# A change to a kernel

A Trainium2 kernel in Tile. Each change is traced through the code before it is run; then its result is given, and at the end why.

## The inputs

The reference program's inputs, by name, type and shape:

~~~text
L0_attn_hidden_states: float32 [8, 512, 256]
L0_attn_Wq: float32 [256, 256]
L0_attn_Wk: float32 [256, 256]
L0_attn_Wv: float32 [256, 256]
L0_attn_Wb: float32 [4, 256]
L0_attn_conv_q: float32 [256, 4]
L0_attn_conv_k: float32 [256, 4]
L0_attn_conv_v: float32 [256, 4]
L0_attn_fir_s: float32 [4, 64, 3]
L0_attn_fir_m: float32 [4, 64, 15]
L0_attn_fir_l: float32 [4, 64, 63]
L0_attn_gate_w: float32 [4, 5, 256]
L0_attn_gate_b: float32 [4, 5]
L0_attn_log_temp: float32 [4, 1]
L0_attn_eps_param: float32 [4, 1]
L0_attn_norm_w: float32 [64]
L0_attn_Wo: float32 [256, 256]
L0_ffn_weight: float32 [256, 256]
L0_ffn_aux_weight1: float32 [256, 256]
L0_ffn_aux_weight2: float32 [256, 256]
L0_ffn_bias: float32 [256]
L1_attn_Wq: float32 [256, 1024]
L1_attn_bq: float32 [1024]
L1_attn_Wkv: float32 [256, 256]
L1_attn_bkv: float32 [256]
L1_attn_Wo: float32 [1024, 256]
L1_ffn_Wr: float32 [48, 256]
L1_ffn_W1: float32 [48, 4, 256, 256]
L1_ffn_b1: float32 [48, 4, 256]
L1_ffn_W2: float32 [48, 4, 256, 64]
L1_ffn_b2: float32 [48, 4, 64]
L2_attn_Wq: float32 [256, 256]
L2_attn_Wk: float32 [256, 256]
L2_attn_Wv: float32 [256, 256]
L2_attn_Wo: float32 [256, 256]
L2_attn_q_scale: float32 [16]
L2_attn_k_scale: float32 [16]
L2_ffn_w_gate: int32 [768, 256]
L2_ffn_w_up: int32 [768, 256]
L2_ffn_w_down: int32 [256, 768]
L3_attn_W_in: float32 [1024, 256]
L3_attn_W_conv: float32 [512, 1, 4]
L3_attn_b_conv: float32 [512]
L3_attn_W_xproj: float32 [48, 512]
L3_attn_W_dt: float32 [512, 16]
L3_attn_b_dt: float32 [512]
L3_attn_A_log: float32 [512, 16]
L3_attn_D: float32 [512]
L3_attn_W_out: float32 [256, 512]
L3_ffn_w_router: float32 [256, 8]
L3_ffn_w1: float32 [8, 256, 512]
L3_ffn_w3: float32 [8, 256, 512]
L3_ffn_w2: float32 [8, 512, 256]
L3_ffn_ws1: float32 [256, 512]
L3_ffn_ws3: float32 [256, 512]
L3_ffn_ws2: float32 [512, 256]
~~~

## The kernel

This version passes the check below. Parts that the changes do not touch are left out, as marked.

~~~python
import math
from contextlib import ExitStack
from itertools import chain
import concourse.bass as bass
import concourse.tile as tile
from concourse import mybir
from concourse._compat import with_exitstack
F32 = mybir.dt.float32
I32 = mybir.dt.int32
U32 = mybir.dt.uint32
U8 = mybir.dt.uint8
AF = mybir.ActivationFunctionType
ALU = mybir.AluOpType
AX = mybir.AxisListType
PSUM = bass.MemoryType.PSUM
DRAM = bass.MemoryType.DRAM
P = 128
NB = 8
L = 512
NT = 4
D = 256
# ... lines 22 to 33 left out
class Kern:
# ... lines 35 to 46 left out
        self.up = self.C[:, C_UP:C_UP + 128]
# ... lines 48 to 64 left out
    def rsqrt(self, v, n, tag, pool=None):
# ... lines 66 to 70 left out
        nc.vector.tensor_scalar(yi, yi, -1.0, float(0x5F3759DF), ALU.mult, ALU.add)
# ... lines 72 to 100 left out
    def norm(self, b, pool):
# ... lines 102 to 105 left out
        for n in range(NT):
            nc.vector.tensor_scalar(
                xn[:, n, :], x[:, n, :], mv[:, n, 0:1], r[:, n:n + 1], ALU.subtract, ALU.mult)
# ... lines 109 to 132 left out
    def add_norm(self, b, ys, pool, tag="yn"):
        nc = self.nc
        mv, r = self.stats(ys, "on")
# ... lines 136 to 138 left out
        for n in range(NT):
            nc.scalar.activation(
                t[:, n, :], ys[n], AF.Identity, bias=nb[:, n:n + 1], scale=r[:, n:n + 1])
        nc.gpsimd.tensor_tensor(self.X[b], self.X[b], t, ALU.add)
    def project_out(self, b, chunks, psum, ptag, pool, tag="yn"):
        nc = self.nc
        ys = []
        for half in range(2):
            ps = psum.tile([P, 2, D], F32, tag=ptag, name=f"py{b}_{half}")
            for j in range(2):
                n = 2 * half + j
# ... lines 150 to 153 left out
                ys.append(ps[:, j, :])
        self.add_norm(b, ys, pool, tag)
# ... lines 156 to 211 left out
def l0_attn(K):
# ... lines 213 to 218 left out
    with ExitStack() as es:
        def pool(stack, name, bufs, **kw):
            return stack.enter_context(tc.tile_pool(name="l0" + name, bufs=bufs, **kw))
        dr = pool(es, "dr", 1, space=DRAM)
        cst, pin = pool(es, "c", 1), pool(es, "in", 1)
        def dram(name, *shape):
            return dr.tile(list(shape), F32, name="l0" + name)
        fd = dram("fd", G * 24, 192)
        rows_d = dram("rows", NB * J, 32 * 64)
# ... lines 228 to 234 left out
        def window(t, offset, *ap):
            a = t[0:1, 0:1]
            return bass.AP(tensor=a.tensor, offset=a.offset + offset, ap=[list(x) for x in ap])
# ... lines 238 to 246 left out
        for r in range(2):
            half = slice(64 * r, 64 * r + 64)
            for c in range(4):
                nc.vector.memset(sel[half, c, 24 + 2 * c + r:25 + 2 * c + r], 1.0)
# ... lines 251 to 257 left out
        def inverse(g):
# ... lines 259 to 286 left out
            nc.gpsimd.affine_select(
                out=T, in_=T, compare_op=ALU.is_gt, fill=0.0, base=0,
                pattern=[[1, 64], [-1, 64]], channel_multiplier=0)
# ... lines 290 to 315 left out
        with ExitStack() as e1:
# ... lines 317 to 319 left out
            with ExitStack() as ef:
                p1, p2, p3 = pool(ef, "a", 1), pool(ef, "b", 2), pool(ef, "d", 3)
                pmm = pool(ef, "pm", 6, space=PSUM)
                prw = pool(ef, "pr", 2, space=PSUM)
                wp = p1.tile([P, 2, 576], F32, tag="S", name="wp")
# ... lines 325 to 333 left out
                def front(b):
# ... lines 335 to 343 left out
                    for j, (col, dst) in enumerate(
                            ((A_K, kT), (A_Q, qT), (A_V, vT[:, :, 64:64 + L]))):
                        for c in range(2):
# ... lines 347 to 353 left out
                            acc = p2.tile([P, L], F32, tag="cacc", name=f"ca{b}_{j}_{c}")
                            nc.scalar.mul(acc, ps, cw[:, 3:4])
                            for s in range(1, 4):
                                nc.vector.scalar_tensor_tensor(
                                    acc[:, s:], ps[:, :L - s], cw[:, 3 - s:4 - s], acc[:, s:],
                                    ALU.mult, ALU.add)
                            nc.scalar.activation(dst[:, c, :], acc, AF.Silu)
# ... lines 361 to 389 left out
                    S = p1.tile([P, NT, H, P], F32, tag="S", name=f"S{b}")
# ... lines 391 to 401 left out
                    for r in range(2):
                        half = slice(64 * r, 64 * r + 64)
                        nc.sync.dma_start(
                            out=window(s_d, (b * 32 + r * 16) * 4096,
                                       (64, 64), (4096, NT * H), (1, 64)),
                            in_=S[half, :, :, half].rearrange("p n h t -> p (n h) t"))
# ... lines 408 to 419 left out
            with ExitStack() as ef:
                p1, p2 = pool(ef, "fa", 1), pool(ef, "fb", 2)
                pmm = pool(ef, "pf", 6, space=PSUM)
                NB_T = 3
                toep = []
                for i in range(NB_T):
# ... lines 426 to 430 left out
                    toep.append(t)
# ... lines 432 to 450 left out
                def gates(h):
# ... lines 452 to 457 left out
                    nc.vector.tensor_tensor(
                        gz[:, h], gz[:, h], gm[:, h, None, :].to_broadcast([P, 5, 64]),
                        ALU.subtract)
# ... lines 461 to 497 left out
                def filters(g):
                    h = g // 8
                    pr = p2.tile([P, 4, 4, 64], F32, tag="pr", name=f"pr{g}")
                    for half in range(2):
                        ps = pmm.tile([P, 2, 4, 64], F32, tag="fir", name=f"pf{g}_{half}")
                        for m in range(2):
                            for r in range(2):
                                c = 4 * r + 2 * half + m
# ... lines 506 to 510 left out
                        nc.vector.tensor_tensor(
                            pr[:, 2 * half:2 * half + 2], ps[:, :, :, ::-1],
# ... lines 513 to 515 left out
                    s1 = p1.tile([P, 4, 2, 64], F32, tag="s1", name=f"s1_{g}")
                    nc.vector.tensor_tensor(s1, pr[:, :, 0:2, :], pr[:, :, 2:4, :], ALU.add)
                    s2 = p2.tile([P, 4, 64], F32, tag="s2", name=f"s2_{g}")
                    nc.vector.tensor_tensor(s2, s1[:, :, 0, :], s1[:, :, 1, :], ALU.add)
# ... lines 520 to 542 left out
        for i in range(3):
            t = p1.tile([P, NT, H, P], F32, name=f"TT{i}")
            nc.gpsimd.memset(t[64:128, :, :, 0:64], 0.0)
            TTs.append(t)
        QPs, Us = [], []
        for i in range(2):
            t = p1.tile([P, 2, 2, 2, P], F32, name=f"QP{i}")
            nc.gpsimd.memset(t, 0.0)
            QPs.append(t)
            t = p1.tile([P, 2, H, 64], F32, name=f"U{i}")
            nc.gpsimd.memset(t, 0.0)
            Us.append(t)
        states = []
        for i in range(4):
            t = p1.tile([P, 2, P], F32, name=f"state{i}")
            nc.gpsimd.memset(t, 0.0)
            states.append(t)
        def loads(b):
            TT = TTs[b % 3]
            TS = p2.tile([P, NT, H, 64], F32, tag="TS", name=f"TS{b}")
            nc.gpsimd.memset(TT[0:64, :, :, 64:128], 0.0)
            for r in range(2):
                half = slice(64 * r, 64 * r + 64)
                nc.sync.dma_start(
                    out=TT[half, :, :, half].rearrange("p n h t -> p (n h) t"),
# ... lines 568 to 591 left out
            return TT, TS, qT, kT, V, F
        def back(b, TT, TS, qT, kT, V, F):
            for m in range(2):
                ns = slice(2 * m, 2 * m + 2)
                ps = pmm.tile([64, 2, H, 64], F32, tag="mm", name=f"pU{b}_{m}")
                for n in range(2):
                    for h in range(H):
                        nc.tensor.matmul(
                            ps[:, n, h, :], lhsT=TS[:, 2 * m + n, h, :],
                            rhs=TT[:, 2 * m + n, h, 64:128], start=True, stop=True)
# ... lines 602 to 609 left out
                nc.scalar.mul(TT[0:64, ns, :, 64:128], ps, -1.0)
                yield
            O = p1.tile([P, NT, H, 64], F32, tag="O", name=f"O{b}", bufs=2)
            os_ = p2.tile([P, NT, H], F32, tag="os", name=f"os{b}")
            S = None
            for n in range(NT):
                u_ = f"{b}_{n}"
                tok = slice(n * P, (n + 1) * P)
                if n % 2 == 0:
                    QP = QPs[b % 2]
                    for r in range(2):
                        half = slice(64 * r, 64 * r + 64)
                        nc.scalar.copy(
                            QP[half, :, :, r, :],
                            qT[half, :, n * P:(n + 2) * P].rearrange("p c (m t) -> p c m t", m=2))
# ... lines 625 to 643 left out
                if n > 0:
# ... lines 645 to 649 left out
                    R = p2.tile([P, D], F32, tag="R", name="R" + u_)
                    nc.vector.tensor_tensor(R, V[:, n], pr, ALU.subtract)
                yield
                pu = pseq.tile([P, H, 64], F32, tag="seq", name="pu" + u_)
                for h in range(H):
                    nc.tensor.matmul(
                        pu[:, h, :], lhsT=TT[:, n, h, :], rhs=R[:, 64 * h:64 * h + 64],
# ... lines 657 to 661 left out
                if n < NT - 1:
# ... lines 663 to 668 left out
                    for r in range(2):
                        half = slice(64 * r, 64 * r + 64)
                        if n == 0:
                            nc.vector.tensor_copy(Sn[half, :, half], pS[half, :, half])
                        else:
                            nc.vector.tensor_tensor(
                                Sn[half, :, half], S[half, :, half], pS[half, :, half], ALU.add)
# ... lines 676 to 708 left out
        while live:
# ... lines 710 to 716 left out
            if begun < NB and len(live) < 2 and steps >= 8:
                live.append(back(begun, *ahead[begun]))
# ... lines 719 to 725 left out
def l0_ffn(K):
# ... lines 727 to 730 left out
    with tc.tile_pool(name="f0c", bufs=1) as cst, tc.tile_pool(name="f0", bufs=3) as sb, \
# ... lines 732 to 742 left out
        for b in range(NB):
            xT = K.norm_T(b, sb, ps4, "mm")
            y = sb.tile([P, NT, D], F32, tag="y", name=f"y{b}")
            for half in range(2):
                ps = ps4.tile([P, 2, D], F32, tag="py", name=f"py{b}_{half}")
                for j in range(2):
                    n = 2 * half + j
# ... lines 750 to 755 left out
                nc.scalar.activation(y[:, 2 * half:2 * half + 2, :], ps, AF.Tanh)
            K.add_norm(b, [y[:, n, :] for n in range(NT)], sb)
def l1_attn(K):
# ... lines 759 to 765 left out
    with ExitStack() as es:
        def pool(name, bufs, **kw):
            return es.enter_context(tc.tile_pool(name="l1" + name, bufs=bufs, **kw))
        cst, sb, s1 = pool("c", 1), pool("a", 2), pool("b", 1)
# ... lines 770 to 781 left out
        def front(b):
            xT = K.norm_T(b, s1, pmm, "mm")
# ... lines 784 to 808 left out
            ps = pS.tile([P, L], F32, tag="S", name="S" + uid)
# ... lines 810 to 837 left out
        def finish(b):
            K.project_out(b, [(OT[b][:, h, :], wo[:, h, :]) for h in range(H)], pmm, "mm", s1)
        def behind(b, h, qt, p):
            if qt == 0:
                if h == 0:
                    OT[b] = s1.tile([P, H, L], F32, tag="OT", name=f"OT{b}")
# ... lines 844 to 852 left out
        for b in range(NB):
            for h in range(H):
                if b and h == 1 + (b < 7):
                    ch.logits(b - 1, s1, pmm, "mm")
# ... lines 857 to 860 left out
                for qt in range(NT):
                    late.append((b, h, qt, scores(b, h, qt)))
# ... lines 863 to 874 left out
class Choice:
    E, NL, K = 48, 10, 128
    GROUPS = ((0, 1), (2, 3), (4, 5), (6,), (7,))
    def __init__(self, K):
        nc, tc = K.nc, K.tc
        self.kern, self.es = K, ExitStack()
        def pool(name, bufs, **kw):
            return self.es.enter_context(tc.tile_pool(name="ch" + name, bufs=bufs, **kw))
        E, NL, k = self.E, self.NL, self.K
        dr, cst, self.sb, self.s1 = pool("d", 1, space=DRAM), pool("c", 1), pool("s", 2), pool("o", 1)
        self.cst = cst
        self.xn_d = dr.tile([NB * L, D], F32, name="xn_d")
        self.out_d = K.dram.tile([NB * L, D], F32, name="out_d")
        self.tab_d = dr.tile([E * NL * k, 2], F32, name="tab_d")
        zero = cst.tile([P, D], F32, name="zero")
        nc.vector.memset(zero, 0.0)
        nc.scalar.dma_start(
            out=self.out_d.rearrange("(n p) d -> p n d", p=P),
            in_=zero[:, None, :].to_broadcast([P, NB * NT, D]))
# ... lines 894 to 898 left out
        for g, seqs in enumerate(self.GROUPS):
            for h in range(2):
                t = seqs[h] * L if len(seqs) == 2 else seqs[0] * L + h * (L // 2)
                nc.gpsimd.memset(self.first[64 * h:64 * h + 64, g:g + 1], float(t))
# ... lines 903 to 905 left out
        self.R = None
# ... lines 907 to 926 left out
    def lists(self, g):
# ... lines 928 to 930 left out
        c = self.s1.tile([P, L], F32, tag="lg1", name=f"lga{g}")[:, 0:n]
        val = self.sb.tile([P, k], F32, tag="val", name=f"val{g}")
        idx = self.sb.tile([P, k], U32, tag="idx", name=f"idx{g}")
# ... lines 934 to 954 left out
    def merge(self, g):
# ... lines 956 to 963 left out
        two = [self.s1.tile([E, 4 * k], F32, tag=f"mg{j}", name=f"mg{g}_{j}")[:, 0:n]
               for j in range(2)]
        R = self.sb.tile([E, 3, k], F32, tag="R", name=f"R{g}")
# ... lines 967 to 974 left out
    def slots(self, cst, sb, psum, ptag):
        K, nc = self.kern, self.kern.nc
        E, NL, k = self.E, self.NL, self.K
        R = self.M[:, 0, :]
# ... lines 979 to 982 left out
        nc.scalar.activation(ex, R, AF.Exp, bias=nm, accum_out=sm)
# ... lines 984 to 993 left out
        for op in (ALU.is_gt, ALU.is_ge):
# ... lines 995 to 998 left out
            cnt.append(c)
        gt, eq = cnt
        nc.vector.tensor_tensor(eq, eq, gt, ALU.subtract)
# ... lines 1002 to 1007 left out
        nc.vector.tensor_tensor_scan(cum, one, eq, 0.0, ALU.mult, ALU.add)
        left = cst.tile([E, 1], F32, name="left")
        nc.vector.tensor_scalar(left, end[:, NL:NL + 1], -1.0, float(k), ALU.mult, ALU.add)
# ... lines 1011 to 1013 left out
        nc.vector.tensor_tensor(out, end[:, 0:NL], end[:, 1:], ALU.subtract)
        nc.vector.tensor_scalar(out, out, float(k), None, ALU.add)
        at = cst.tile([E, NL], F32, name="at")
        nc.vector.tensor_tensor(at, self.start, end[:, 0:NL], ALU.subtract)
        ati = cst.tile([E, NL], U32, name="ati")
# ... lines 1019 to 1023 left out
        for b in range(1, NL):
            t = cst.tile([E, 2 * k], F32, name=f"win{b}")
            nc.gpsimd.indirect_dma_start(
                out=t, out_offset=None, in_=flat,
                in_offset=bass.IndirectOffsetOnAxis(ap=ati[:, b:b + 1], axis=0))
# ... lines 1029 to 1037 left out
        iT = cst.tile([P, E], U32, name="iT")
        nc.vector.tensor_copy(iT, ps[:, 1, :])
        return wT, iT
    def counters(self):
        nc, cst, E, k = self.kern.nc, self.cst, self.E, self.K
        self.slot = cst.tile([E, k], F32, name="slot")
        self.start = cst.tile([E, self.NL], F32, name="start")
        for t, n, step, m in ((self.slot, k, 1, 0), (self.start, self.NL, k, self.NL * k)):
            i = self.s1.tile([E, k], I32, tag="io", name=f"io{m}")[:, 0:n]
            nc.gpsimd.iota(i, [[step, n]], base=0, channel_multiplier=m)
            nc.gpsimd.tensor_copy(t, i)
def l1_ffn(K):
# ... lines 1050 to 1053 left out
    with ExitStack() as es:
        es.enter_context(ch.es)
        def pool(name, bufs, **kw):
            return es.enter_context(tc.tile_pool(name="f1" + name, bufs=bufs, **kw))
        cst = pool("c", 1)
# ... lines 1059 to 1067 left out
        for e in range(E):
# ... lines 1069 to 1075 left out
            nc.gpsimd.indirect_dma_start(
                out=xg, out_offset=None, in_=ch.xn_d[:, :],
                in_offset=bass.IndirectOffsetOnAxis(ap=iT[:, e:e + 1], axis=0))
# ... lines 1079 to 1084 left out
            for half in range(2):
                ph = pH.tile([P, 4, P], F32, tag="h", name=f"h{e}_{half}")
                for j in range(4):
                    s, m = 2 * half + j // 2, j % 2
# ... lines 1089 to 1092 left out
                for j in range(4):
                    q = 4 * half + j
# ... lines 1095 to 1105 left out
            nc.gpsimd.indirect_dma_start(
                out=ch.out_d[:, :],
                out_offset=bass.IndirectOffsetOnAxis(ap=iT[:, e:e + 1], axis=0),
                in_=yw, in_offset=None, compute_op=ALU.add)
# ... lines 1110 to 1115 left out
def l2_attn(K):
# ... lines 1117 to 1121 left out
    with ExitStack() as es:
        def pool(name, bufs, **kw):
            return es.enter_context(tc.tile_pool(name="l2" + name, bufs=bufs, **kw))
        cst, sb, s1, s3 = pool("c", 1), pool("a", 2), pool("b", 1), pool("d", 3)
# ... lines 1126 to 1142 left out
        def front(b, res):
            QKP, VA = qkp[b % 2], va[b % 2]
            K.late(b, s1)
            yield
            xT = K.norm_T(b, s1, pmm, "mm")
            ss = sb.tile([P, NT * 32], F32, tag="ss", name=f"ss{b}")
            for n in range(NT):
# ... lines 1150 to 1163 left out
                sq = s1.tile([P, 32, 16], F32, tag="sq", name=f"sq{b}_{n}")
# ... lines 1165 to 1204 left out
        def maxima(b, g, QKP, KT, VA):
            MX = mx[g % 2]
            QZ = strips(b, g, QKP)
            for qt in (3, 2, 1, 0):
                n = (qt + 1) * P
                tiles = []
                for j in range(4):
                    ps = pS.tile([P, L], F32, tag="S", name=f"S{b}_{g}_{qt}_{j}")
                    nc.tensor.matmul(
                        ps[:, 0:n], lhsT=QZ[:, j, qt * P:n], rhs=KT[:, g, 0:n], start=True, stop=True)
                    tiles.append(ps)
                for j in range(4):
                    junk = s1.tile([P, L], F32, tag="junk", name=f"junk{b}_{g}_{qt}_{j}")
# ... lines 1218 to 1226 left out
        def weigh(b, g, QZ, O, QKP, KT, VA):
            po = pO.tile([P, L], F32, tag="o", name=f"o{b}_{g}")
            for kt in range(NT):
                n = L - kt * P
                PT = s3.tile([P, 4, L], F32, tag="PT", name=f"PT{b}_{g}_{kt}")[:, :, 0:n]
                for j in range(4):
                    ps = pS.tile([P, L], F32, tag="S", name=f"T{b}_{g}_{kt}_{j}")
# ... lines 1234 to 1237 left out
                nc.gpsimd.affine_select(
                    PT[:, :, 0:P], PT[:, :, 0:P], pattern=[[0, 4], [1, P]],
                    compare_op=ALU.is_ge, fill=0.0, base=0, channel_multiplier=-1)
# ... lines 1241 to 1258 left out
        def finish(b, O):
            OT = s1.tile([P, 2, L], F32, tag="OT", name=f"OT{b}")
# ... lines 1261 to 1266 left out
            K.project_out(b, [(OT[:, k, :], wo[:, k, :]) for k in range(2)], pmm, "mm", s1)
# ... lines 1268 to 1271 left out
        for b in range(NB):
            nxt = front(b + 1, res[b + 1]) if b + 1 < NB else iter(())
            O = s1.tile([P, NT, D], F32, tag="O", name=f"O{b}")
# ... lines 1275 to 1288 left out
def l2_ffn(K):
    nc, tc = K.nc, K.tc
    wi = K.W["l2_ffn"].bitcast(I32)
    with ExitStack() as es:
        def pool(name, bufs, **kw):
            return es.enter_context(tc.tile_pool(name="f2" + name, bufs=bufs, **kw))
        cst, sb = pool("c", 1), pool("a", 2)
# ... lines 1296 to 1310 left out
        for b in range(NB):
            xT = K.norm_T(b, sb, pmm, "mm")
            hT = sb.tile([P, 6, L], F32, tag="hT", name=f"hT{b}")
            for c in range(6):
                pg = []
                for j in range(2):
# ... lines 1317 to 1321 left out
                    pg.append(ps)
# ... lines 1323 to 1326 left out
def l3_attn(K):
# ... lines 1328 to 1333 left out
    with ExitStack() as es:
        def pool(name, bufs, **kw):
            return es.enter_context(tc.tile_pool(name="l3" + name, bufs=bufs, **kw))
        cst, s1, s2, s3 = pool("c", 1), pool("a", 1), pool("b", 2), pool("d", 3)
# ... lines 1338 to 1341 left out
        dr = pool("dr", 2, space=DRAM)
# ... lines 1343 to 1364 left out
        def front(b, res):
            xT = K.norm_T(
                b, s1, pmm, "mm", xn=K.norm_act(b, s1), dst=s1.tile([P, 2, L], F32, tag="xT", name=f"xT{b}"))
            yield
            u = s1.tile([P, 4, L], F32, tag="u", name=f"u{b}")
# ... lines 1370 to 1388 left out
            xd_d = dr.tile([32, L], F32, tag="xd", name=f"xdd{b}")
# ... lines 1390 to 1392 left out
            for c in range(4):
# ... lines 1394 to 1404 left out
                nc.vector.scalar_tensor_tensor(ps, ps, -1.0, e, ALU.add, ALU.subtract)
                nc.vector.tensor_tensor(ps, lg, ps, ALU.subtract)
# ... lines 1407 to 1410 left out
            res.update(xT=xT, u=u, dl=dl, du=du, xd=xd,
                       rows=xd_d.rearrange("(j n) t -> n j t", j=2))
        def inputs(b, n):
            du, xd, rows = res[b]["du"], res[b]["xd"], res[b]["rows"]
            dB = s3.tile([P, 4, L], F32, tag="dB", name=f"dB{b}_{n}")
            C = s4.tile([P, L], F32, tag="C", name=f"C{b}_{n}")
            nc.sync.dma_start(out=C, in_=rows[n, 1].partition_broadcast(P))
# ... lines 1418 to 1424 left out
            else:
                B = s2.tile([P, L], F32, tag="B", name=f"B{b}_{n}")
                nc.sync.dma_start(out=B, in_=rows[n, 0].partition_broadcast(P))
                nc.gpsimd.tensor_tensor(
                    dB, du, B[:, None, :].to_broadcast([P, 4, L]), ALU.mult)
            return dB, C
        def out(b, yT):
            K.project_out(
                b, [(yT[:, c, :], W[:, c, M_OUT:M_OUT + D]) for c in range(4)], pmm, "mm", s1, tag="xn")
        def gate(b, py, sr):
            for c in range(4):
                nc.vector.tensor_tensor(sr[:, c, :], py[c], sr[:, c, :], ALU.mult)
            return sr
        def summed(state):
            if state is None:
                return
            py, hs, n = state
            for j, h in enumerate(hs):
                for c in range(2):
                    nc.tensor.matmul(
                        py[2 * j + c], lhsT=K.ident, rhs=h[:, c, :], start=False,
                        stop=(n == NS - 1))
        res = [{} for _ in range(NB)]
        for _ in front(0, res[0]):
            pass
        order = [(b, n) for b in range(NB) for n in range(NS)]
        ready = {k: inputs(*k) for k in order[:2]}
        py = sr = last = None
        nxt = iter(())
        for k, (b, n) in enumerate(order):
            if n == 0:
                nxt = front(b + 1, res[b + 1]) if b + 1 < NB else iter(())
                dl, u = res[b]["dl"], res[b]["u"]
            if n == NS - 2:
                for _ in nxt:
                    pass
            dB, C = ready.pop((b, n))
            if k + 2 < len(order):
                ready[order[k + 2]] = inputs(*order[k + 2])
            hs = []
            for c in range(4):
                dA = pA.tile([P, L], F32, tag="dA", name=f"dA{b}_{n}_{c}")
                nc.scalar.activation(dA, dl[:, c, :], AF.Exp, scale=A[:, c, n:n + 1])
                if c % 2 == 0:
                    hs.append(s6.tile([P, 2, L], F32, tag="h", name=f"h{b}_{n}_{c}"))
                nc.vector.tensor_tensor_scan(
                    hs[-1][:, c % 2, :], dA, dB[:, c, :], 0.0, ALU.mult, ALU.add)
            for h in hs:
                nc.gpsimd.tensor_tensor(h, h, C[:, None, :].to_broadcast([P, 2, L]), ALU.mult)
            summed(last)
            if n == 0:
                yT = gate(b - 1, py, sr) if b else None
                py = [pY.tile([P, L], F32, tag=f"y{c}", name=f"y{b}_{c}") for c in range(4)]
                for c in range(4):
                    nc.tensor.matmul(
                        py[c], lhsT=dg[:, c, 4, :], rhs=u[:, c, :], start=True, stop=False)
                if b:
                    out(b - 1, yT)
                sr = s1.tile([P, 4, L], F32, tag="sr", name=f"sr{b}")
                for c in range(4):
                    nc.scalar.copy(sr[:, c, :], project_in(b, 4 + c, res[b]["xT"]))
                nc.scalar.activation(flat(sr), flat(sr), AF.Silu)
                K.log_exp_tables()
            last = (py, hs, n)
            next(nxt, None)
        summed(last)
        out(NB - 1, gate(NB - 1, py, sr))
        K.log_exp = False
def l3_ffn(K):
    nc, tc = K.nc, K.tc
    w = K.W["l3_ffn"]
    wr = w[:, 0:16].rearrange("p (k n) -> p k n", k=2)
    iota = w[:, 16:24]
    i = K.i
    E, TT = 8, NB * NT
    BK = 256
    NBLK = (2 * NB * L + E * (BK - 1)) // BK
    with ExitStack() as es:
        def pool(name, bufs, **kw):
            return es.enter_context(tc.tile_pool(name="f3" + name, bufs=bufs, **kw))
# ... lines 1505 to 1511 stand in the diff
        pG = pool("pg", 4, space=PSUM)
# ... lines 1513 to 1527 stand in the diff
                t = wp.tile([P, k, s.shape[-1]], F32, tag=nm, name=f"{nm}_{uid}")
                nc.sync.dma_start(out=t, in_=sel(s).rearrange("(k p) n -> p k n", p=P))
                ts.append(t)
            return ts
        def experts(xT, n, ws, uid):
            w1, w3, _ = ws
            m = L // n
            hT = (s1 if n == L else sb).tile([P, 4, n], F32, tag=f"hT{n}", name=f"hT{uid}")
            for c in range(0, 4, m):
                pg = []
                for ww in (w1, w3):
                    ps = pG.tile([P, m, n], F32, tag="g", name=f"g{uid}_{c}_{len(pg)}")
                    for q in range(m):
                        for k in range(2):
                            nc.tensor.matmul(
                                ps[:, q, :], lhsT=ww[:, k, (c + q) * P:(c + q + 1) * P],
                                rhs=xT[:, k, :], start=(k == 0), stop=(k == 1))
                    pg.append(ps)
                s = s3.tile([P, m, n], F32, tag="s", name=f"s{uid}_{c}")
                nc.scalar.activation(s, pg[0], AF.Silu)
                nc.vector.tensor_tensor(hT[:, c:c + m, :], s, pg[1], ALU.mult)
            return hT
        def down(hT, ts, w2, uid):
            ps = pY.tile([P, 2, D], F32, tag="y", name=f"y{uid}")
            for j, n in enumerate(ts):
                for c in range(4):
                    nc.tensor.matmul(
                        ps[:, j, :], lhsT=hT[:, c, n * P:(n + 1) * P], rhs=w2[:, c, :],
                        start=(c == 0), stop=(c == 3))
            return ps
        def shared_weights(uid):
            return load_weights([i["l3f_s1"], i["l3f_s3"], i["l3f_s2"]], uid, lambda s: s)
        XN, O = [], []
        for j in range(2):
            O.append(cst.tile([P, E, TT], F32, name=f"O{j}"))
        def route(b):
            xn = cst.tile([P, NT, R_END], F32, name=f"xnr{b}")
            XN.append(xn)
            x = K.X[b]
            mv, r = K.stats([x[:, n, :] for n in range(NT)], "ln")
            for n in range(NT):
                nc.vector.tensor_scalar(
                    xn[:, n, 0:D], x[:, n, :], mv[:, n, 0:1], r[:, n:n + 1], ALU.subtract, ALU.mult)
            dst = spare[:, b - 5] if b >= 5 else None
            t = K.norm_T(b, sx, pmm, "mm", xn=xn, dst=dst)
            pl = pmm.tile([P, NT, E], F32, tag="mm", name=f"pl{b}")
            for n in range(NT):
                for k in range(2):
                    nc.tensor.matmul(
                        pl[:, n, :], lhsT=t[:, k, n * P:(n + 1) * P], rhs=wr[:, k, :],
                        start=(k == 0), stop=(k == 1))
            g = sb.tile([P, NT, E], F32, tag="g", name=f"g{b}")
            m = sb.tile([P, NT], F32, tag="m", name=f"m{b}")
            nc.vector.tensor_reduce(m, pl, AX.X, ALU.max)
            nc.vector.tensor_tensor(g, pl, m[:, :, None].to_broadcast([P, NT, E]), ALU.subtract)
            nc.scalar.activation(g, g, AF.Exp)
            nc.vector.tensor_reduce(m, g, AX.X, ALU.add)
            nc.vector.reciprocal(m, m)
            nc.vector.tensor_tensor(g, g, m[:, :, None].to_broadcast([P, NT, E]), ALU.mult)
            v8 = sb.tile([P, NT, 8], F32, tag="v8", name=f"v8{b}")
            i8 = sb.tile([P, NT, 8], U32, tag="i8", name=f"i8{b}")
            for n in range(NT):
                nc.vector.max(v8[:, n, :], g[:, n, :])
                nc.vector.max_index(i8[:, n, :], v8[:, n, :], g[:, n, :])
            f8 = sb.tile([P, NT, 8], F32, tag="f8", name=f"f8{b}")
            nc.vector.tensor_copy(f8, i8)
            nc.vector.tensor_scalar(v8, v8, 2.0 / 3.0, None, ALU.mult)
            nc.gpsimd.tensor_copy(xn[:, :, R_ID], ti[:, b * NT:(b + 1) * NT])
            nc.vector.tensor_tensor(xn[:, :, R_DW], v8[:, :, 0], v8[:, :, 1], ALU.subtract)
            nc.gpsimd.tensor_copy(xn[:, :, R_W1], v8[:, :, 1])
            nc.gpsimd.tensor_copy(xn[:, :, R_E0], f8[:, :, 0])
            for j in range(2):
                nc.vector.tensor_tensor(
                    O[j][:, :, b * NT:(b + 1) * NT].rearrange("p e n -> p n e"),
                    iota[:, None, :].to_broadcast([P, NT, E]),
                    f8[:, :, j:j + 1].to_broadcast([P, NT, E]), ALU.is_equal)
            return t
        def places():
            M = cst.tile([P, E, TT], F32, name="M")
            nc.vector.tensor_tensor(M, O[0], O[1], ALU.add)
            ones = cst.tile([P, P], F32, name="ones")
            nc.vector.memset(ones, 1.0)
            ps = pmm.tile([P, 2, E, TT], F32, tag="mm", name="prank")
            for j, t in enumerate((K.up, ones)):
                nc.tensor.matmul(
                    ps[:, j].rearrange("p e n -> p (e n)"), lhsT=t,
                    rhs=M.rearrange("p e n -> p (e n)"), start=True, stop=True)
            keep = cst.tile([P, E, TT], F32, name="keep")
            nc.vector.memset(keep, 1.0)
            nc.vector.memset(keep[:, :, 0:1], 0.0)
            cnt = cst.tile([P, E, TT], F32, name="cnt")
            flat = "p e n -> p (e n)"
            nc.vector.tensor_tensor_scan(
                cnt.rearrange(flat), keep.rearrange(flat), ps[:, 1].rearrange(flat), 0.0,
                ALU.mult, ALU.add)
            nb = cst.tile([P, E], F32, name="nb")
            nbi = cst.tile([P, E], I32, name="nbi")
            nc.vector.tensor_scalar(nb, cnt[:, :, TT - 1], BK - 1.0, None, ALU.add)
            nc.vector.tensor_copy(nbi, nb)
            nc.vector.tensor_single_scalar(
                nbi, nbi, BK.bit_length() - 1, ALU.arith_shift_right)
            nc.vector.tensor_copy(nb, nbi)
            end = cst.tile([P, E], F32, name="end")
            nc.vector.tensor_tensor_scan(end, ones[:, 0:E], nb, 0.0, ALU.mult, ALU.add)
            base = cst.tile([P, E], F32, name="base")
            nc.vector.tensor_tensor(base, end, nb, ALU.subtract)
            pos = cst.tile([P, E, TT], F32, name="pos")
            nc.vector.tensor_tensor(pos, cnt, ps[:, 1], ALU.subtract)
            nc.vector.tensor_tensor(pos, pos, ps[:, 0], ALU.add)
            nc.vector.tensor_tensor(pos, pos, M, ALU.subtract)
            nc.vector.scalar_tensor_tensor(
                pos, base[:, :, None].to_broadcast([P, E, TT]), float(BK), pos,
                ALU.mult, ALU.add)
            rows = []
            for j in range(2):
                t = cst.tile([P, E, TT], F32, name=f"pj{j}")
                nc.vector.tensor_tensor(t, O[j], pos, ALU.mult)
                f = cst.tile([P, TT], F32, name=f"pf{j}")
                nc.vector.tensor_reduce(f, t.rearrange("p e n -> p n e"), AX.X, ALU.add)
                r = cst.tile([P, TT], U32, name=f"row{j}")
                nc.vector.tensor_copy(r, f)
                rows.append(r)
            jt = cst.tile([P, NBLK], I32, name="jt")
            nc.gpsimd.iota(jt, [[1, NBLK]], base=0, channel_multiplier=0)
            jf = cst.tile([P, NBLK], F32, name="jf")
            nc.gpsimd.tensor_copy(jf, jt)
            ge = cst.tile([P, NBLK, E - 1], F32, name="ge")
            nc.vector.tensor_tensor(
                ge, jf[:, :, None].to_broadcast([P, NBLK, E - 1]),
                end[:, None, 0:E - 1].to_broadcast([P, NBLK, E - 1]), ALU.is_ge)
            ef = cst.tile([P, NBLK], F32, name="ef")
            nc.vector.tensor_reduce(ef, ge, AX.X, ALU.add)
            ei = cst.tile([1, NBLK], I32, name="ei")
            nc.vector.tensor_copy(ei, ef[0:1, :])
            return rows, ef, ei
        def shared(b, t, ws):
            hT = experts(t, L, ws, f"s{b}")
            a = sb.tile([P, NT, D], F32, tag="acc", name=f"acc{b}")
            for half in range(2):
                ps = down(hT, (2 * half, 2 * half + 1), ws[2], f"s{b}_{half}")
                nc.scalar.activation(
                    a[:, 2 * half:2 * half + 2, :], ps, AF.Copy, scale=1.0 / 3.0)
            nc.sync.dma_start(
                out=acc[b * L:(b + 1) * L].rearrange("(n p) d -> p n d", p=P), in_=a)
        def after(ins, earlier):
            tc.add_manual_dep(
                ins.ins, earlier.ins.name,
                mybir.DependencyInfo(mybir.DependencyClass.Sync, mybir.DependencyReason.DATA),
                reason="rows written by it")
        def block(j):
            e = nc.values_load(
                ei[0:1, j:j + 1], engines=[mybir.EngineType.SP], min_val=0, max_val=E - 1)
            ws = load_weights(
                [i["l3f_w1"], i["l3f_w3"], i["l3f_w2"]], f"b{j}",
                lambda s: s[bass.ds(e, 1)].rearrange("o d n -> (o d) n"))
            xb = s3.tile([P, 2, R_END], F32, tag="xb", name=f"xb{j}")
            ld = nc.sync.dma_start(
# ... lines 1685 to 1696 stand in the diff
                    nc.tensor.transpose(
                        ps[:, k, n * P:(n + 1) * P], xb[:, n, k * P:(k + 1) * P], K.ident)
            xT = sb.tile([P, 2, BK], F32, tag="xbT", name=f"xbT{j}")
            nc.vector.tensor_copy(xT, ps)
            hT = experts(xT, BK, ws, f"b{j}")
            ps = down(hT, (0, 1), ws[2], f"b{j}")
# ... lines 1703 to 1711 stand in the diff
        rows, ef, ei = places()
        sorted_ = []
        for b in range(NB):
            for n in range(NT):
                col = b * NT + n
                for j in range(2):
                    sc = nc.gpsimd.indirect_dma_start(
                        out=xs[:, :],
                        out_offset=bass.IndirectOffsetOnAxis(ap=rows[j][:, col:col + 1], axis=0),
                        in_=XN[b][:, n, :], in_offset=None)
                    after(sc, cleared)
                    if sorted_:
                        tc.declare_no_dep(sc.ins, group="f3xs", reason="distinct rows")
                    tc.add_to_no_dep_group("f3xs", sc.ins)
# ... lines 1726 to 1731 stand in the diff
        K.log_exp = True
        for b in range(NB):
# ... lines 1734 to 1739 stand in the diff
          ("l1_attn", load_l1_attn, l1_attn), ("l1_ffn", load_l1_ffn, l1_ffn),
          ("l2_attn", load_l2_attn, l2_attn), ("l2_ffn", load_l2_ffn, l2_ffn),
          ("l3_attn", load_l3_attn, l3_attn), ("l3_ffn", load_l3_ffn, l3_ffn))
@with_exitstack
def kernel_body(ctx: ExitStack, tc: tile.TileContext, i: dict, out: bass.AP,
                         layers=LAYERS):
    K = Kern(ctx, tc, i)
    layers[0][1](K)
    K.load_x(i["x"])
    for n, (_, _, run) in enumerate(layers):
        if n + 1 < len(layers):
            layers[n + 1][1](K)
        run(K)
    for b in range(NB):
        tc.nc.sync.dma_start(out=out[b].rearrange("(n p) d -> p n d", p=P), in_=K.X[b])
def layout(a):
    import numpy as np
    f = np.float32
    c = np.zeros((P, C_END), f)
    r = np.arange(P)
    c[:, C_ID:C_ID + P] = np.eye(P, dtype=f)
    c[:, C_CAUS:C_CAUS + P] = np.where(r[None, :] > r[:, None], f(NEG), f(0))
    c[:, C_UP:C_UP + P] = r[:, None] <= r[None, :]
    for lv in range(7):
        n = 1 << lv
        blk = r // n
        m = (blk[:, None] // 2 == blk[None, :] // 2) & (blk[:, None] % 2 == 0) & (
            blk[None, :] % 2 == 1)
        c[:, C_LEV + lv * P:C_LEV + (lv + 1) * P] = np.where(m, f(-1), f(0))
    c[:, C_IOTA:C_IOTA + 8] = np.arange(8, dtype=f)
    d = 128
    ang = np.arange(L, dtype=f)[:, None] * np.exp(
        f(-math.log(10000.0)) * np.arange(0, d, 2, dtype=f) / f(d))[None, :]
    pe = np.zeros((L, d), f)
    pe[:, 0::2] = np.sin(ang)
    pe[:, 1::2] = np.cos(ang)
    def cat(*xs):
        return np.concatenate(xs, axis=1)
    def col(v):
        return v.reshape(-1, 1)
    g = {"consts": c, "l1_pe": pe.T, "x": a["L0_attn_hidden_states"]}
    p = {k[8:]: v for k, v in a.items() if k.startswith("L0_attn_")}
    g["l0_w"] = cat(
        p["Wq"].T, p["Wk"].T, p["Wv"].T, p["Wo"].T, p["Wb"].T, p["gate_w"].reshape(20, D).T,
        p["conv_q"], p["conv_k"], p["conv_v"], p["fir_s"].reshape(D, 3),
        p["fir_m"].reshape(D, 15), p["fir_l"].reshape(D, 63), col(np.tile(p["norm_w"], 4)))
    g["l0_row"] = np.concatenate(
        [p["gate_b"].reshape(-1), p["log_temp"].reshape(-1), p["eps_param"].reshape(-1)])
    g["l0f_w"] = cat(a["L0_ffn_weight"].T, a["L0_ffn_aux_weight1"], a["L0_ffn_aux_weight2"])
    g["l0f_b"] = a["L0_ffn_bias"].reshape(1, D)
    g["l1_w"] = cat(a["L1_attn_Wq"], a["L1_attn_Wkv"])
    g["l1_wo"] = a["L1_attn_Wo"]
    g["l1_b"] = np.concatenate([a["L1_attn_bq"], a["L1_attn_bkv"][:P]]).reshape(9, P).T
    g["l1_bv"] = a["L1_attn_bkv"][P:].reshape(1, P)
    g["l1f_wr"] = a["L1_ffn_Wr"].T
    g["l1f_b1"] = a["L1_ffn_b1"].reshape(384, P).T
    g["l1f_w1"], g["l1f_w2"] = a["L1_ffn_W1"], a["L1_ffn_W2"]
    g["l1f_b2"] = a["L1_ffn_b2"].reshape(48, D)
    g["l2_w"] = cat(a["L2_attn_Wq"].T, a["L2_attn_Wk"].T, a["L2_attn_Wv"].T)
    g["l2_wo"] = a["L2_attn_Wo"].T
    g["l2_row"] = np.concatenate([a["L2_attn_q_scale"], a["L2_attn_k_scale"]])
    g["l2f_gu"] = cat(a["L2_ffn_w_gate"].T, a["L2_ffn_w_up"].T)
    g["l2f_d"] = a["L2_ffn_w_down"].T
    p = {k[8:]: v for k, v in a.items() if k.startswith("L3_attn_")}
    g["l3_win"] = p["W_in"].T
    g["l3_w"] = cat(p["W_out"].T, p["W_xproj"].T, p["W_conv"].reshape(512, 4), col(p["b_conv"]),
                    col(p["b_dt"]), p["A_log"], col(p["D"]))
    g["l3_wdt"] = p["W_dt"].T
    g["l3f_wr"] = a["L3_ffn_w_router"]
    g["l3f_w1"], g["l3f_w3"], g["l3f_w2"] = a["L3_ffn_w1"], a["L3_ffn_w3"], a["L3_ffn_w2"]
    g["l3f_s1"], g["l3f_s3"], g["l3f_s2"] = a["L3_ffn_ws1"], a["L3_ffn_ws3"], a["L3_ffn_ws2"]
    return {k: np.ascontiguousarray(v) for k, v in g.items()}
def kernel(**inputs):
    import numpy as np
    import concourse.bacc as bacc
    from concourse.bass_utils import run_bass_kernel_spmd
    nc = bacc.Bacc("TRN2", target_bir_lowering=False, num_devices=1)
    arrays = layout({k: np.asarray(v) for k, v in inputs.items()})
    aps = {k: nc.dram_tensor(k, v.shape, mybir.dt.from_np(v.dtype), kind="ExternalInput").ap()
           for k, v in arrays.items()}
# ... lines 1820 to 1824 left out
~~~

## The check

Each version is built for the chip and then run in the instruction-level simulator with its race detector on. The run must end, and the outputs must be finite and agree with the reference within bounds. A version can fail by a data race, a semaphore race, a deadlock, NaN or inf, wrong values, a read of memory that it has not written, or a refusal by the build. The simulator fills memory that was never written with NaN and refuses most reads of bytes that still belong to an earlier tile. Tile gives a tile its slot at its first write; tiles of one tag take their slots in the order in which the code first writes them, while other ready work may be reordered; a deadlock over slots is found when the kernel is built.

## Change 1, to the kernel above

~~~diff
--- before.py
+++ after.py
@@ -1505,7 +1505,8 @@
         dr = pool("dr", 1, space=DRAM)
         R_ID, R_DW, R_W1, R_E0, R_END = D, D + 1, D + 2, D + 3, D + 4
         xs = dr.tile([NBLK * BK, R_END], F32, name="xs")
-        acc = dr.tile([NB * L + P, D], F32, name="acc")
+        acc = dr.tile([NB * L, D], F32, name="acc")
+        ys = dr.tile([2 * NB * L + 1 + P, D], F32, name="ys")
         cst, wp, sb, s1, s3 = pool("c", 1), pool("w", 2), pool("a", 2), pool("b", 1), pool("d", 3)
         sx = pool("x", 5)
         pmm = pool("pm", 2, space=PSUM)
@@ -1513,15 +1514,14 @@
         pY = pool("py", 2, space=PSUM)
         zero = cst.tile([P, R_END], F32, name="zero")
         nc.vector.memset(zero, 0.0)
-        nc.sync.dma_start(out=acc[NB * L:NB * L + P, :], in_=zero[:, 0:D])
         zi = cst.tile([P, 1], I32, name="zi")
-        nc.gpsimd.iota(zi, [[1, 1]], base=NB * L, channel_multiplier=1)
+        nc.gpsimd.iota(zi, [[1, 1]], base=2 * NB * L + 1, channel_multiplier=1)
         nc.vector.tensor_copy(zero[:, R_ID:R_ID + 1], zi)
         cleared = nc.scalar.dma_start(
             out=xs.rearrange("(n p) d -> p n d", p=P),
             in_=zero[:, None, :].to_broadcast([P, NBLK * BK // P, R_END]))
         ti = cst.tile([P, TT], I32, name="ti")
-        nc.gpsimd.iota(ti, [[P, TT]], base=0, channel_multiplier=1)
+        nc.gpsimd.iota(ti, [[2 * P, TT]], base=1, channel_multiplier=2)
         def load_weights(src, uid, sel):
             ts = []
             for nm, s, k in zip(("w1", "w3", "w2"), src, (2, 2, 4)):
@@ -1685,12 +1685,14 @@
                 out=xb, in_=xs[j * BK:(j + 1) * BK].rearrange("(n p) d -> p n d", p=P))
             for sc in sorted_:
                 after(ld, sc)
+            eq = s3.tile([P, 2], F32, tag="eq", name=f"eq{j}")
+            nc.gpsimd.tensor_scalar(eq, xb[:, :, R_E0], ef[:, j:j + 1], None, ALU.is_equal)
             wt = s3.tile([P, 2], F32, tag="wt", name=f"wt{j}")
-            nc.vector.scalar_tensor_tensor(
-                wt, xb[:, :, R_E0], ef[:, j:j + 1], xb[:, :, R_DW], ALU.is_equal, ALU.mult)
-            nc.vector.tensor_tensor(wt, wt, xb[:, :, R_W1], ALU.add)
-            it = s3.tile([P, 2], U32, tag="it", name=f"it{j}")
-            nc.vector.tensor_copy(it, xb[:, :, R_ID])
+            nc.gpsimd.tensor_tensor(wt, eq, xb[:, :, R_DW], ALU.mult)
+            nc.gpsimd.tensor_tensor(wt, wt, xb[:, :, R_W1], ALU.add)
+            nc.gpsimd.tensor_tensor(eq, xb[:, :, R_ID], eq, ALU.subtract)
+            it = sx.tile([P, 2], U32, tag="it", name=f"it{j}")
+            nc.gpsimd.tensor_copy(it, eq)
             ps = pmm.tile([P, 2, BK], F32, tag="mm", name=f"pxb{j}")
             for k in range(2):
                 for n in range(2):
@@ -1703,9 +1705,13 @@
             y = s3.tile([P, 2, D], F32, tag="yb", name=f"yb{j}")
             for n in range(2):
                 nc.scalar.activation(y[:, n, :], ps[:, n, :], AF.Copy, scale=wt[:, n:n + 1])
-                nc.gpsimd.indirect_dma_start(
-                    out=acc[:, :], out_offset=bass.IndirectOffsetOnAxis(ap=it[:, n:n + 1], axis=0),
-                    in_=y[:, n, :], in_offset=None, compute_op=ALU.add)
+                sc = nc.gpsimd.indirect_dma_start(
+                    out=ys[:, :], out_offset=bass.IndirectOffsetOnAxis(ap=it[:, n:n + 1], axis=0),
+                    in_=y[:, n, :], in_offset=None)
+                if given:
+                    tc.declare_no_dep(sc.ins, group="f3ys", reason="distinct rows")
+                tc.add_to_no_dep_group("f3ys", sc.ins)
+                given.append(sc)
         ws = shared_weights("sh")
         spare = K.wslot("spare_attn")[:, 0:3072].rearrange("p (b k n) -> p b k n", b=3, k=2)
         ts = [route(b) for b in range(NB)]
@@ -1726,6 +1732,7 @@
                     sorted_.append(sc)
         for b in range(NB):
             shared(b, ts[b], ws)
+        given = []
         for j in range(NBLK):
             block(j)
         K.log_exp_tables()
@@ -1734,6 +1741,14 @@
             y = sx.tile([P, NT, D], F32, tag="xT", name=f"yl{b}")
             nc.sync.dma_start(
                 out=y, in_=acc[b * L:(b + 1) * L].rearrange("(n p) d -> p n d", p=P))
+            for t in range(2):
+                c = XN[2 * (b % 4) + t][:, :, 0:D]
+                ld = nc.sync.dma_start(
+                    out=c, in_=ys[2 * b * L:2 * (b + 1) * L].rearrange(
+                        "(n p t) d -> t p n d", p=P, t=2)[t])
+                for sc in given:
+                    after(ld, sc)
+                nc.vector.tensor_tensor(y, y, c, ALU.add)
             K.add_norm(b, [y[:, n, :] for n in range(NT)], sb)
         K.log_exp = False
 LAYERS = (("l0_attn", load_l0_attn, l0_attn), ("l0_ffn", load_l0_ffn, l0_ffn),
~~~

### Trace

1. Hunks in order.
- Hunk 1: DRAM `acc` shrinks from 4224 to 4096 rows; new DRAM `ys` of 2·4096+1+128 = 8321 rows × 256.
- Hunk 2: the zero DMA into `acc[NB*L:]` goes; the padding id `zi` starts at 8193; `ti` becomes 1 + 256·col + 2p.
- Hunk 3: new tile `eq` (`s3`, tag "eq"); the `wt` and `it` arithmetic moves from VectorE to GpSimd; `it` moves to `sx` (5 slots) and holds id − eq.
- Hunk 4: the accumulating scatter into `acc` becomes a plain scatter into `ys`, in no-dep group "f3ys", recorded in `given`.
- Hunk 5: `given = []` before the block loop.
- Hunk 6: two loads from `ys` per sequence into `XN[2*(b%4)+t][:, :, 0:D]`, each after all `given`, each added into `y`.

2. Token ids. Token T = 128·col + p, so `ti` = 2T+1: 1 for T=0, 8191 for T=4095, exact in fp32. In `block(j)`, `eq` = (`R_E0` == `ef[:, j]`) is 1 when block j belongs to the token's first choice. The row `xb[:, :, R_ID] - eq` is then 2T for the first choice and 2T+1 for the second. `wt` = eq·(v0−v1) + v1 is the old formula; its `eq` read is traced before `eq` is overwritten, on one tracked tile. The blocks of expert e are those with `end[e-1] <= j < end[e]`, which is what `ef` counts. Provided `max_index` gives two different experts, each of rows 0..8191 is written by exactly one scatter. The largest real row, 8191, lies inside `ys`.

3. Padding rows. `zero[:, R_ID]` holds 8193+p, so 8193..8320, with `R_E0` = 0. `cleared` puts partition p into `xs` row n·128+p, and `xb` loads with the same `(n p)` split, so a padding row in partition p carries id 8193+p. In a block of expert 0, `eq` = 1 and the row is 8192+p; otherwise 8193+p. The range is 8192..8320, the last row of 8321. Within one DMA `ef[:, j]` is the same on every partition, so padding indices stay unique and never meet a real row.

4. Do padding writes repeat across DMAs? NBLK = (8192 + 8·255)//256 = 10232//256 = 39, so `xs` has 9984 rows and 9984 − 8192 = 1792 are padding. Each of the 78 scatters carries 128 rows. The padding lands in only 129 rows of `ys`, so at least one row is written 14 times or more by different DMAs. For an unused trailing block, `ef` = 7, `eq` = 0, and both n = 0 and n = 1 write rows 8193..8320 whole. The overlap holds for any routing.

5. Are those writes ordered? The old scatter into `acc[:, :]` had Tile's write-after-write edge between every pair. The new lines are `tc.declare_no_dep(sc.ins, group="f3ys", reason="distinct rows")` and `tc.add_to_no_dep_group("f3ys", sc.ins)`, which drop that edge for every scatter after the first. Slot reuse remains. Tag "yb" has 3 slots, so the writes of `y` for block j+3 wait for the scatters of block j; tag "it" has 5 slots, so j+5 waits for j. Scatters n=0 and n=1 of one block, and blocks j, j+1, j+2, have nothing between them. The Trainium skill, page "DMA: Bandwidth & Descriptors", states that two DMAs on one queue are not ordered and that only the completion semaphore orders them.

6. How "f3xs" differs. There `rows[j]` gives every (token, choice) its own place, so the claim of distinct rows is true byte for byte, and `after(sc, cleared)` orders the fill. For "f3ys" the claim fails on rows 8192..8320. A concrete pair: an expert whose last block holds fewer than 128 tokens has padding at partitions above its count in n=0 and on all partitions in n=1, so both scatters write the same rows back to back. With the sum of `nb` below 39, block 38 is entirely padding and does the same. If no expert has a short tail, 1792 padding rows over at most 8 tails of under 256 rows still force an average of 224 per tail when all 39 blocks are used, which exceeds 128. Either way some block has both scatters on common rows. The data are zeros (zero input, `wt` = 0), so values are unharmed, but the two writes are unordered on the same DRAM bytes.

7. Is a declared pair exempt in the race detector? The printed lines show only that the declaration removes the edge, with a reason string; the Trainium skill does not say how the detector treats it. By the code alone, two overlapping DMA writes have no semaphore between them.

8. GpSimd operands. `xb`, `ef`, `eq`, `wt`, `it` are all SBUF, so no PSUM rule is touched. All start at partition 0, and Tile tracks the tiles. `ef[:, j:j + 1]` is a [128,1] fp32 pointer scalar. The fp32 to U32 `tensor_copy` carries whole numbers. Whether `is_equal` with a pointer scalar, or this cast, is accepted on GpSimd, the Trainium skill does not say, so a small chance of refusal stays.

9. Final loads. `ys[2bL : 2(b+1)L]` has 1024 rows; `(n p t)` with p=128, t=2 gives n=4, and row 2bL + 256n + 2p + t = 2T+t for T = 512b + 128n + p, matching the layout of `y`. For b=7 the slice ends at 8192, so padding is never read. Every row read was written in step 2, and `after(ld, sc)` over all 78 scatters orders it. Rows are 1 KiB contiguous runs, 512 descriptors in total.

10. Reuse of `XN`. b=0 uses XN[0], XN[1]; b=3 uses XN[6], XN[7]; b=4 returns to XN[0], XN[1]; b=7 to XN[6], XN[7]. These are live `cst` tiles. Earlier readers include the "f3xs" scatters (`in_=XN[b][:, n, :]`), which precede every `xb` load by `after(ld, sc)`, hence every `ys` scatter, hence these loads. The overwrite at b=4 follows the add of b=0 through Tile's tracking of the same tile. The sum y = shared/3 + both weighted experts equals the old accumulation.

11. Removed zero DMA and slots. `acc` rows 0..4095 are all written by `shared`, and the removed tail rows no longer exist. `given` is bound before `block(0)` runs. SBUF grows by a few 32-byte slots. Tag "it" is freed by scatters that wait on no later block, so no slot cycle forms.

12. Weighing. Indices, bounds, coverage and the final sum close in steps 2, 3, 9 and 10. The open fault is step 5 and 6: scatters declared independent write the same padding rows of `ys` with nothing ordering them, for any input. A build refusal from step 8 would come earlier but is unsupported; an exemption for declared pairs would allow a pass, since values are right. The forecast is a write-write data race on `ys`.

Verdict before the run: it fails with a data race (chance of passing: 36 in 100).

### Result

The version failed with a data race.

~~~text
RaceCondition: Single-core race (core 0)
WRITE(ys_28830) without proper synchronization with prior op WRITE(ys_28830) that updates DMASW3_49 to 400, but this WRITE only waited on DMASW3_49 >= 384. Both are SDMA packets (numbered per (queue, engine) ring, over the whole run, in the order their producers registered them): prior is packet #195 on SWDGE queue 0 (qPoolDynamic) engine 1; current is packet #196 on SWDGE queue 0 (qPoolDynamic) engine 1: same ring (engine 1), but no packet from #195 up to (not including) #196 carries DMB or WB, and a bit on the later packet itself orders nothing before it. Remedy: DMB or WB on the earlier pac [cut]
Prior Instruction I-31320 :  PL DMACopy wait:S[Activation_49]>=3307 out=[dt.float32@ys_28830_set:[[256, 8321], [1, 256]]] in=[dt.float32@yb13_31316_set:[[512, 128], [1, 256]], dt.uint32@it13_31271_set:[[2, 128], [1, 1]], R[Pool_last_index_31318]] queue=qPoolDynamic mode=Copy oob_is_err=True cce_op=AluOpType.bypass single_packet=False ant_dge_precooked=False  update:S[DMASW3_49]+=16
Current Instruction I-31324 :  PL DMACopy wait:S[Activation_49]>=3308 out=[dt.float32@ys_28830_set:[[256, 8321], [1, 256]]] in=[dt.float32@yb13_31316_set+256:[[512, 128], [1, 256]], dt.uint32@it13_31271_set+1:[[2, 128], [1, 1]], R[Pool_last_index_31322]] queue=qPoolDynamic mode=Copy oob_is_err=True cce_op=AluOpType.bypass single_packet=False ant_dge_precooked=False  update:S[DMASW4_49]+=16
~~~

## Trying a fix

Steps 5 and 6 found it: the prior write is I-31320 from `yb13`, half 0, taking DMASW3_49 to 400; I-31324, half 1, waited only for 384. Packets #195 and #196 share ring 1. The message is cut inside its remedy. Padding needs its own `ys` row per place.

~~~diff
--- before.py
+++ after.py
@@ -1507,5 +1507,5 @@
         xs = dr.tile([NBLK * BK, R_END], F32, name="xs")
         acc = dr.tile([NB * L, D], F32, name="acc")
-        ys = dr.tile([2 * NB * L + 1 + P, D], F32, name="ys")
+        ys = dr.tile([2 * NB * L + 1 + NBLK * BK, D], F32, name="ys")
         cst, wp, sb, s1, s3 = pool("c", 1), pool("w", 2), pool("a", 2), pool("b", 1), pool("d", 3)
         sx = pool("x", 5)
@@ -1692,4 +1692,9 @@
             nc.gpsimd.tensor_tensor(wt, wt, xb[:, :, R_W1], ALU.add)
             nc.gpsimd.tensor_tensor(eq, xb[:, :, R_ID], eq, ALU.subtract)
+            for n in range(2):
+                nc.gpsimd.tensor_scalar(
+                    xb[:, n, R_E0:R_E0 + 1], xb[:, n, R_ID:R_ID + 1],
+                    float(2 * NB * L), float((2 * j + n) * P), ALU.is_gt, ALU.mult)
+            nc.gpsimd.tensor_tensor(eq, eq, xb[:, :, R_E0], ALU.add)
             it = sx.tile([P, 2], U32, tag="it", name=f"it{j}")
             nc.gpsimd.tensor_copy(it, eq)
~~~

Padding ids exceed 8192 and gain 128·(2j+n), so halves get disjoint rows. The shift by `eq` applies only to expert 0, whose blocks come first, and meets no later row. The largest row is 8193+9983 = 18176, the last of 18177. Real ids gain 0. No SBUF is added: the spent `R_E0` column holds the offset. DRAM grows by about 10 MB. A second fault in the `XN` loads or on the shared semaphores could still show. Chance of passing: 84 in 100.

The patched version passed the check.

The pass confirms that the patched build, its `XN` loads and its semaphores raise no further fault in the simulator; the patched version was not run on a chip. The patch cures the fault: padding gets disjoint rows, so "distinct rows" becomes true and the scatters stay unordered. It costs a larger `ys` and three more GpSimd instructions per block, and it overwrites the spent `R_E0` column. The printed `f3xs` declaration needs no mending, since its rows are distinct.

## Why change 1 failed

The Trainium skill, page "DMA: Bandwidth & Descriptors", gives the rule: one ring does not order two writes, while a wait on the earlier DMA's full completion count does. In the passing kernel padding also shared rows, `acc` 4096+p, but no declaration removed Tile's write-after-write edges. By the code the values are safe: both padding writes carry zeros, and the loads stop at row 8191.

The trace in hindsight. The forecast before the run was right. Steps 4 to 6 decided it, and step 6 described the reported kind of pair, n=0 and n=1 of one block. The counts 39, 9984, 1792, 129 and 224 hold.

Step 9's "512 descriptors in total" is right only for one load: 128×4 = 512 runs, and 8192 over the 16 loads.

The result settles step 7: a declared pair is not exempt. It settles step 8 for the build, which accepted the GpSimd `is_equal` and the cast. Step 2 assumed two different experts from `max_index`; the pass of the patched version supports that for the test's inputs only.

To carry over. When indirect scatters are declared independent on the ground of distinct rows, work out the destination index of the padding entries too, across both scatters of a block and across blocks. A dump row shared by padding was safe from the race check only while the scatters were ordered.
